# A change to a kernel

A Trainium2 kernel in raw Bass. Each change is traced through the code before it is run; then its result is given, and at the end why.

## The inputs

From the reference program:

~~~python
kernel_name = 'mk_xattn_ffn_d4_seqx_r8_77b4ba'
~~~

The reference program's inputs, by name, type and shape:

~~~text
x: float32 [16, 64, 512]
ctx_4096: float32 [16, 64, 512]
mask_1x1xSxS2_ff0: float32 [1, 1, 64, 64]
L0_xattn_Wq: float32 [64, 64]
L0_xattn_bq: float32 [64]
L0_xattn_Wk: float32 [64, 64]
L0_xattn_bk: float32 [64]
L0_xattn_Wv: float32 [64, 64]
L0_xattn_bv: float32 [64]
L0_xattn_Wo: float32 [64, 64]
L0_xattn_bo: float32 [64]
L0_ffn_A: float32 [8, 16, 512]
L0_ffn_B: float32 [8, 512, 16]
L0_ffn_Wr: float32 [8, 512]
L0_ffn_br: float32 [8]
L1_xattn_Wq: float32 [1536, 512]
L1_xattn_Wk: float32 [384, 512]
L1_xattn_Wv: float32 [384, 512]
L1_xattn_Wo: float32 [512, 1536]
L1_ffn_A: float32 [4, 16, 512]
L1_ffn_B: float32 [4, 512, 16]
L1_ffn_Wr: float32 [4, 512]
L2_xattn_q_proj_w: float32 [4096, 512]
L2_xattn_k_proj_w: float32 [1024, 512]
L2_xattn_v_proj_w: float32 [1024, 512]
L2_xattn_o_proj_w: float32 [512, 4096]
L2_xattn_q_norm_w: float32 [128]
L2_xattn_k_norm_w: float32 [128]
L2_ffn_W_base: float32 [512, 512]
L2_ffn_b_base: float32 [512]
L2_ffn_W_router: float32 [8, 512]
L2_ffn_b_router: float32 [8]
L2_ffn_lora_A: float32 [8, 512, 16]
L2_ffn_lora_B: float32 [8, 16, 512]
L3_xattn_Wq: float32 [512, 4096]
L3_xattn_Wk: float32 [512, 1024]
L3_xattn_Wv: float32 [512, 1024]
L3_xattn_Wo: float32 [4096, 512]
L3_xattn_q_norm_w: float32 [128]
L3_xattn_k_norm_w: float32 [128]
L3_ffn_weight_packed: int32 [4096, 32]
L3_ffn_weight_scales: float32 [4096]
L3_ffn_weight_zeros: float32 [4096]
L3_ffn_bias: float32 [512]
~~~

## The kernel

This version passes the check below. Parts that the changes do not touch are left out, as marked.

~~~python
from contextlib import ExitStack
import numpy as np
import concourse.bass as bass
from concourse import mybir
ALU = mybir.AluOpType
ACT = mybir.ActivationFunctionType
AX = mybir.AxisListType
F32 = mybir.dt.float32
F32R = mybir.dt.float32r
I32 = mybir.dt.int32
P = 128
D = 512
KD = D // P
B, S = 16, 64
T = B * S // P
HG = 4
NB = 2
W0 = 16
H0 = 8
PAD0 = W0 // 2
KW = D + W0
# ... lines 22 to 31 left out
        self.scale = float(d) ** -0.5
        self.steps = groups * T
        self.end = n0 + self.steps
        self.cols = HG * d + 2 * d
# ... lines 36 to 39 left out
class Experts:
    def __init__(self, experts, rank, dense, slot, c0):
        self.e, self.r, self.dense, self.slot, self.c0 = experts, rank, dense, slot, c0
        self.er = experts * rank
        self.cols = self.er + experts
def build(nc, a):
# ... lines 46 to 57 stand in the diff
        def at(name, shape, dt, offset):
            n = int(np.prod(shape[1:])) * 4
            return nc.alloc_sbuf_tensor_at(name, shape, dt, offset=offset), offset + (n + 31) // 32 * 32
        base = (used + 31) // 32 * 32
        X, o = at("x", [P, T, D], F32, base)
        HT_at = o
# ... lines 64 to 70 stand in the diff
            if s == 0:
                wo0_at = o
            wo_at = o
            WOh[s], o = at(f"wo_hi{s}", [P, HG, D], F32R, o)
            WOl[s], o = at(f"wo_lo{s}", [P, HG, D], F32R, o)
# ... lines 76 to 79 left out
        ident, o = at("ident", [P, P], F32, o)
        ident_r, o = at("ident_r", [P, P], F32R, o)
# ... lines 82 to 85 left out
        st, o = at("ln_stats", [P, T, 6], F32, o)
# ... lines 87 to 101 left out
        work = o
# ... lines 103 to 109 left out
        qT, o = at("qT", [P, HG * P], F32, o)
        kT, o = at("kT", [P, 2 * P], F32, o)
# ... lines 112 to 133 left out
        pair, o = at("pairs", [P, T, 8, 8], F32, o)
        pair2, o = at("pairs2", [P, T, 4, 4], F32, o)
        gates, o = at("gates", [P, T, 8], F32, o)
        assert o <= nc.sbuf_usable_end
        packed, o = at("packed", [P, 4, 256], I32, wo_at)
        low4, o = at("low4", [P, 4, 256], I32, o)
        wdq, o = at("w_dequant", [P, 4, 8, 32, 2], F32, o)
# ... lines 141 to 187 stand in the diff
        sems = {}
        def sem(name):
            if name not in sems:
                sems[name] = ctx.enter_context(nc.semaphore(name))
            return sems[name]
# ... lines 193 to 199 left out
        def prime(eng, who):
            for name in STEP[who]:
                eng.sem_inc(sem(name), START)
        def tile_of(H, k, t, s):
# ... lines 204 to 209 stand in the diff
            return ps["qT"] if t == 0 else ps[("y", "oT", "kT")[(t - 1) % 3]]
        def norm_bank(phase, t):
            if phase % 2:
                return ps[("q", "kv")[t % 2]]
            return ps[("s", "pT", "qT", "kT", "s", "pT", "s", "pT")[t]]
        @block.sync
        def _(sp):
            sp.dma_start(w0[:, :, :], a["w0"]).then_inc(sem("w0_in"), 16)
            sp.dma_start(b0[:, :], a["b0"]).then_inc(sem("b0_in"), 16)
            for h in range(T // 2):
# ... lines 220 to 226 stand in the diff
            sp.dma_start(knorm[:, :], a["knorm"]).then_inc(sem("small_in"), 16)
            sp.dma_start(rb[0][:, :], a["f0_rb"].partition_broadcast(P)).then_inc(sem("small_in"), 16)
            sp.dma_start(rb[1][:, :], a["f2_rb"].partition_broadcast(P)).then_inc(sem("small_in"), 16)
            sp.dma_start(tri[:, :], a["tri"].partition_broadcast(P)).then_inc(sem("small_in"), 16)
            sp.dma_start(bias[:, :], a["f2_bias"].partition_broadcast(P)).then_inc(sem("small_in"), 16)
            sp.dma_start(wsc[:, :, :], a["scales"].rearrange("(t p) g -> p t g", p=P)).then_inc(sem("small_in"), 16)
            sp.dma_start(wze[:, :, :], a["zeros"].rearrange("(t p) g -> p t g", p=P)).then_inc(sem("small_in"), 16)
            def load(c, k, src):
# ... lines 235 to 237 left out
                sp.dma_start(stage[c % 2][0:rows, 0:n], src).then_inc(sem(f"stage{c % 2}"), 16)
# ... lines 239 to 241 left out
            def load_group(l, g, name):
                for c in range(KD):
                    load(c, l.c0 + g * CHUNKS + c, a[name + "_qkv"][bass.ds(g, 1), c].rearrange("o p n -> (o p) n"))
                for c in range(2):
                    load(c, l.c0 + g * CHUNKS + KD + c,
# ... lines 247 to 258 stand in the diff
            load_experts(F1, a["f1_ar"])
            sp.wait_ge(sem("x_add"), L1.end)
            sp.dma_start(Bf[0:F1.er, :], a["f1_b"]).then_inc(sem("ff_in"), 16)
# ... lines 262 to 264 left out
            sp.wait_ge(sem("x_add"), L2.end)
            sp.dma_start(Bf[:, :], a["f2_b"]).then_inc(sem("ff_in"), 16)
# ... lines 267 to 269 left out
            sp.dma_start(bias[:, :], a["f3_bias"].partition_broadcast(P)).then_inc(sem("bias_in"), 16)
            sp.wait_ge(sem("y_mm"), L3.end - T)
            sp.dma_start(packed[:, :, :], a["packed"].rearrange("(t p) c -> p t c", p=P)).then_inc(sem("pk_in"), 16)
            for t in range(T):
                sp.wait_ge(sem("dense_add"), T + t + 1)
                sp.dma_start(a["out"][t * P:(t + 1) * P, :], X[:, t, :]).then_inc(sem("out"), 16)
            sp.wait_ge(sem("out"), 16 * T)
        @block.tensor
# ... lines 278 to 286 stand in the diff
                    pe.matmul(out, sh, mh, start=(k == 0), stop=False)
                    pe.matmul(out, sh, ml, start=False, stop=False)
                    last = pe.matmul(out, sl, mh, start=False, stop=(k == n - 1))
                return last
            def norm_T(phase, t):
# ... lines 292 to 296 left out
                for k in range(KD):
                    last = pe.transpose(bank[:, k * P:(k + 1) * P], xn[t % 2][:, k * P:(k + 1) * P], ident[:, :])
                last.then_inc(sem("ln_T"), 1)
            def windowed_attention():
                banks = ("q", "kv", "s", "qT", "kT", "pT")
                pe.wait_ge(sem("w0_in"), 16)
                for m in range(3 * T):
# ... lines 304 to 308 left out
                            pe.wait_ge(sem("v_ev"), (m - 6) // 2 + 1)
# ... lines 310 to 316 left out
                    pe.matmul(ps[banks[m % 6]][:, :], w0[:, j, :], moving, start=True, stop=True).then_inc(sem("l0_mm"), 1)
                def head_sums(w, h, m):
                    pe.wait_ge(sem("prod"), w * (T // 2) + (m + 1))
                    if m == 0:
                        pe.wait_ge(sem("dots_ev"), w + 1)
                    for e in range(2):
                        t = 2 * m + e
                        c = 32 * (t % 4)
# ... lines 325 to 401 stand in the diff
                wk = wdq[:, :, :, :, :].rearrange("p t g j e -> p t (g j e)")
                for o_ in range(4):
                    last = pe.transpose(bank[:, o_ * P:(o_ + 1) * P], wk[:, o_, k * P:(k + 1) * P], ident[:, :])
                last.then_inc(sem("wdq_T"), 1)
            def experts(f, phase, index, x_done, part=None):
                xf = index * T
                if f is None:
                    wh, wl, cols, n_dense = WQh[1], WQl[1], 0, T
                else:
                    wh, wl, cols, n_dense = WQh[f.slot], WQl[f.slot], f.cols, 0
# ... lines 412 to 431 left out
                def gates_T(h):
                    pe.wait_ge(sem("gated"), 2 * index + h + 1)
                    for j in range(4):
                        last = pe.transpose(ps[("qT", "kT")[h]][0:f.er, j * P:j * P + P],
# ... lines 436 to 488 left out
            def attention(l, phase, fill):
# ... lines 490 to 531 left out
                def transpose_p(n):
# ... lines 533 to 540 left out
                    else:
                        for hp in range(2):
                            last = pe.transpose(ps["pT"][:, hp * P:(hp + 1) * P], sc[:, hp * P:(hp + 1) * P],
                                                ident[:, :])
                    last.then_inc(sem("pT_mm"), 1)
                def values(n, v):
# ... lines 547 to 549 left out
                    if l.tiles == 2:
                        for b in range(NB):
                            c = slice(b * 2 * P, (b + 1) * 2 * P)
                            last = passes(ps["oT"][0:d, c], [(vh[v][:, b * d:(b + 1) * d], vl[v][:, b * d:(b + 1) * d],
                                                              pTh[:, c], pTl[:, c])])
                    else:
                        last = passes(ps["oT"][0:d, :], [(vh[v][:, 0:d], vl[v][:, 0:d], pTh[:, :], pTl[:, :])])
# ... lines 557 to 621 left out
                                fill[1]()
                project_out(l.end - 1, T - 1, slots[1], 0, spare=6)
# ... lines 624 to 629 stand in the diff
            attention(L1, 2, ahead(F1, 3, 1, L1.end))
            experts(F1, 3, 1, L1.end)
            attention(L2, 4, ahead(F2, 5, 2, L2.end))
            experts(F2, 5, 2, L2.end)
            attention(L3, 6, ahead(None, 7, 3, L3.end))
            experts(None, 7, 3, L3.end)
        @block.scalar
# ... lines 637 to 643 stand in the diff
            def copy(out, in_):
                return act.activation(out, in_, ACT.Copy)
            def cut_hi(c, k, out, rows, n, src_view=None):
# ... lines 647 to 650 left out
                copy(out, src).then_inc(sem("w_hi"), 1)
            def cut_experts(f, only=None):
                n = f.cols + (D if f.dense else 0)
                for c in range(KD) if only is None else (only,):
                    cut_hi(c, f.c0 + c, WQh[f.slot][:, c, 0:n], P, n)
# ... lines 656 to 663 left out
            def norm_x(phase, t):
# ... lines 665 to 667 left out
                act.activation(xn[t % 2][:, :], X[:, t, :], ACT.Identity, bias=shift[:, t:t + 1],
                               scale=rstd[:, t:t + 1]).then_inc(sem("ln_xn"), 1)
# ... lines 670 to 673 left out
            def windowed_attention():
                act.wait_ge(sem("b0_in"), 16)
                for m in range(3 * T):
# ... lines 677 to 679 left out
                        continue
                    dst = (q0[:, t, :], K0[:, t, PAD0:PAD0 + D])[j]
# ... lines 682 to 722 stand in the diff
                    act.wait_ge(sem("lr_mm"), index * T + max(t, 1) + 1)
                    copy(lr[:, t, 0:f.cols], lr_bank(t, f.cols)).then_inc(sem("lr_ev"), 1)
                def gate_exp(h):
                    if index < 2:
                        act.wait_ge(sem("gate_in"), 2 * index + h + 1)
# ... lines 728 to 732 left out
                         ps[("qT", "kT")[h]][0:f.er, :]).then_inc(sem("gT_ev"), 1)
# ... lines 734 to 766 left out
                copy(WQh[1][:, k, 0:D], ps[("qT", "kT", "s", "pT")[k]][:, :]).then_inc(sem("wdq_hi"), 1)
            def attention(l, f, phase):
                d = l.d
                def v_and_squares(n, v):
                    act.wait_ge(sem("kv_mm"), n + 1)
                    act.wait_ge(sem("av_mm"), n - 3)
                    kv = ps["kv"][:, 0:l.tiles * 2 * d].rearrange("p (j c) -> p j c", j=l.tiles)
# ... lines 774 to 786 left out
                         ps["qT"][0:d, :].rearrange("p (h b q) -> p h b q", h=HG, b=NB)).then_inc(sem("qT_ev"), 1)
                def exps(n):
                    act.wait_ge(sem("ssub"), n + 1)
                    act.activation(sc[:, 0:4 * l.keys], sc[:, 0:4 * l.keys], ACT.Exp,
                                   scale=1.0 if l.masked else l.scale).then_inc(sem("exp"), 1)
                def pT_out(n):
# ... lines 793 to 795 left out
                        copy(pTh[:, :], ps["pT"][:, :]).then_inc(sem("pT_hi"), 1)
                    else:
                        for b in range(NB):
                            last = copy(pTh[b * S:(b + 1) * S, b * 2 * P:(b + 1) * 2 * P],
# ... lines 800 to 805 left out
                def oT_out(n):
# ... lines 807 to 809 left out
                        copy(by_head(oTh), from_batch(ps["oT"])).then_inc(sem("oT_hi"), 1)
                        return
                    copy(by_head(oTh)[:, :, 0:3], from_batch(ps["oT"])[:, :, 0:3])
                    for c in range(3):
                        last = copy(oTh[d:P, c * P:(c + 1) * P].rearrange("p (b q) -> p b q", b=NB), tail_of(c))
# ... lines 815 to 885 left out
            def cut_ctx(c):
                act.wait_ge(sem("ctxT_in"), 16)
                copy(HTh[:, c, :, :, 0], ctxT[:, c, :].rearrange("p (b j) -> p b j", b=B)).then_inc(sem("ctx_hi"), 1)
            windowed_attention()
            norm_x(1, 0)
            norm_x(1, 1)
            for t in range(4):
# ... lines 893 to 899 stand in the diff
            experts(F0, 1, cuts)
# ... lines 901 to 912 left out
                    norm_x(7, t + 2)
        @block.gpsimd
        def _(pool):
            prime(pool, "pool")
            pool.sem_inc(sem("pair"), 4)
            pool.memset(mhalf[:, :], -0.5).then_inc(sem("mhalf"), 1)
            pool.wait_ge(sem("mhalf"), 1)
            def sub(out, in0, in1):
                return pool.tensor_tensor(out, in0, in1, ALU.subtract)
            def cut_lo(c, k, out, hi, rows, n, src_view=None):
# ... lines 923 to 926 left out
                sub(out, src, hi.bitcast(F32)).then_inc(sem("w_lo"), 1)
            def cut_experts(f, chunks=range(KD)):
                n = f.cols + (D if f.dense else 0)
                for c in chunks:
                    cut_lo(c, f.c0 + c, WQl[f.slot][:, c, 0:n], WQh[f.slot][:, c, 0:n], P, n)
# ... lines 932 to 987 left out
            def add_bias(phase, tiles):
                for t in tiles:
                    pool.wait_ge(sem("ln_xn"), phase * T + t + 1)
# ... lines 991 to 1018 stand in the diff
                sub(HTl[:, c, :, :, 0], ctxT[:, c, :].rearrange("p (b j) -> p b j", b=B),
                    HTh[:, c, :, :, 0].bitcast(F32)).then_inc(sem("ctx_lo"), 1)
# ... lines 1021 to 1046 left out
            pool.wait_ge(sem("bias_in"), 16)
            add_bias(7, range(T))
# ... lines 1049 to 1057 stand in the diff
                ins.then_inc(sem("dve_link"), 1)
                dve.wait_ge(sem("dve_link"), links[0])
            def sub(out, in0, in1):
                return dve.tensor_tensor(out, in0, in1, ALU.subtract)
            def stats(t):
                dve.bn_stats(st[:, t, :], X[:, t, :]).then_inc(sem("ln_st"), 1)
            def mean_var(phase, h):
                for t in range(4 * h, 4 * h + 4):
                    dve.wait_ge(sem("ln_st"), phase * T + t + 1)
                    dve.bn_aggr(mv[:, t, :], st[:, t, :]).then_inc(sem("ln_mv"), 1)
# ... lines 1068 to 1071 left out
            def windowed_attention():
                for pad in (K0, V0):
                    dve.memset(pad[:, :, 0:PAD0], 0.0)
                    dve.memset(pad[:, :, PAD0 + D:KW], 0.0).then_inc(sem("pads"), 1)
                dve.memset(mx0[:, :], -3.0e38).then_inc(sem("max_l0"), 1)
# ... lines 1077 to 1080 left out
                                      b0[:, 2:3], None, ALU.add).then_inc(sem("v_ev"), 1)
# ... lines 1082 to 1105 left out
                dve.wait_ge(sem("pads"), 2)
                dve.wait_ge(sem("l0_ev"), 2 * T)
# ... lines 1108 to 1114 stand in the diff
                    dve.tensor_tensor(pair_of[m][:, :, :], q0[:, tt, :], K0[:, tt, bass.ds(w, D)],
                                      ALU.mult).then_inc(sem("prod"), 1)
# ... lines 1117 to 1123 left out
                            if m == 0:
                                running_max(i * 2 + (h - 2))
# ... lines 1126 to 1192 stand in the diff
                dve.wait_ge(sem("lr_ev"), index * T + 4 * h + 4)
                if index == 0:
                    dve.wait_ge(sem("small_in"), SMALL)
                logits = lr[:, tt, f.er:f.er + e]
                over_e = lambda v: v[:, tt].unsqueeze(2).to_broadcast([P, 4, e])
                zv, ev, wv, gv = z[:, tt, 0:e], z2[:, tt, 0:e], z3[:, tt, 0:e], gates[:, tt, 0:e]
                pv, qv = pair[:, tt, 0:e, 0:e], pair2[:, tt, :, :]
# ... lines 1200 to 1250 left out
            def experts(f, phase):
                index = (phase - 1) // 2
                dense = (lambda *tiles: dense_add(0, tiles)) if f.dense else (lambda *tiles: None)
                def x_update(t):
                    dve.wait_ge(sem("ff_mm"), index * T + t + 1)
                    dve.tensor_tensor(X[:, t, :], X[:, t, :], ps[("oT", "y", "q", "kv")[t % 4]][:, :], ALU.add)\
                        .then_inc(sem("x_ff"), 1)
# ... lines 1258 to 1301 left out
                    kv = ps["kv"][:, 0:l.tiles * 2 * d].rearrange("p (j c) -> p j c", j=l.tiles)
# ... lines 1303 to 1320 left out
                    kv = ps["kv"][:, 0:l.tiles * 2 * d].rearrange("p (j c) -> p j c", j=l.tiles)[:, :, 0:d]
# ... lines 1322 to 1336 left out
                    src = ps["kT"][0:d, 0:l.tiles * P]
# ... lines 1338 to 1367 left out
                        sub(pTl[:, :], ps["pT"][:, :], pTh[:, :].bitcast(F32)).then_inc(sem("pT_lo"), 1)
# ... lines 1369 to 1379 left out
                        sub(by_head(oTl), from_batch(ps["oT"]), by_head(oTh).bitcast(F32)).then_inc(sem("oT_lo"), 1)
# ... lines 1381 to 1388 left out
                def x_update(n, t):
                    dve.wait_ge(sem("y_mm"), n + 1)
                    dve.tensor_tensor(X[:, t, :], X[:, t, :], ps["y"][:, :], ALU.add).then_inc(sem("x_add"), 1)
# ... lines 1392 to 1506 left out
def kernel(**inputs):
# ... lines 1508 to 1511 left out
    def pair_rows(w):
        out = np.zeros((P, P), w.dtype)
        out[:S, :S] = w.T
        out[S:, S:] = w.T
        return out
# ... lines 1517 to 1521 left out
    def group_out(wo, groups, d):
        w = wo.reshape(groups, HG, d, D)
        if HG * d == 3 * P:
            w = np.concatenate([w[:, 0:3], w[:, 3].reshape(groups, 3, P - d, D)], 2)
        return np.ascontiguousarray(w.transpose(0, 2, 1, 3).reshape(groups, P, -1))
    def rows(w):
        return np.ascontiguousarray(w.T.reshape(KD, P, -1))
# ... lines 1529 to 1538 stand in the diff
        "ctxT": np.ascontiguousarray(v["ctx_4096"].reshape(B * S, D).T.reshape(KD, P, B * S)),
        "mask": v["mask_1x1xSxS2_ff0"].reshape(S, S),
# ... lines 1541 to 1549 stand in the diff
        "f0_b": np.ascontiguousarray(v["L0_ffn_B"].transpose(0, 2, 1).reshape(P, D)),
        "f0_rb": v["L0_ffn_br"],
        "f1_ar": rows(np.concatenate([ranks(v["L1_ffn_A"]), v["L1_ffn_Wr"]], 0)),
        "f1_b": np.ascontiguousarray(v["L1_ffn_B"].transpose(0, 2, 1).reshape(64, D)),
# ... lines 1554 to 1579 left out
~~~

## The check

Each version is built for the chip and then run in the instruction-level simulator with its race detector on. The run must end, and the outputs must be finite and agree with the reference within bounds. A version can fail by a data race, a semaphore race, a deadlock, NaN or inf, wrong values, a read of memory that it has not written, or a refusal by the build. The simulator fills memory that was never written with NaN and refuses most reads of bytes that still belong to an earlier tile.

## Change 1, to the kernel above

~~~diff
--- before.py
+++ after.py
@@ -46,12 +46,26 @@
     L1 = Attention(4, 96, 2, None, False, 1, START, 4)
     L2 = Attention(8, 128, 1, 1e-5, True, 0, L1.end, L1.c0 + CHUNKS * 4 + 4)
     L3 = Attention(8, 128, 2, 1e-6, False, 1, L2.end, L2.c0 + CHUNKS * 8 + 4)
-    F0 = Experts(8, 16, False, 0, 0)
+    F0 = Experts(8, 16, False, 2, 0)
     F1 = Experts(4, 16, False, 1, L1.c0 + CHUNKS * 4)
     F2 = Experts(8, 16, True, 0, L2.c0 + CHUNKS * 8)
     SMALL = 16 * 10
-    SUMS = 6
-    SUM_AT = (7, 9, 13, 15, 16 + 1, 16 + 5)
+    HD = S // H0
+    RING = 6
+    steps0 = [(p, w) for p in range(2) for w in range(W0)]
+    direct = lambda p, w: w >= W0 - 2 or (p == 0 and w < 2)
+    added = []
+    pair_no, released = {}, []
+    for j, (p, w) in enumerate(steps0):
+        if direct(p, w) or w % 2 == 0:
+            added.append(j)
+        if not direct(p, w) and w % 2 == 0:
+            pair_no[j] = len(pair_no)
+    for j, (p, w) in enumerate(steps0):
+        if j in added:
+            released.append(("acc_mm", 4 * added.index(j) + 4))
+        else:
+            released.append(("pair", pair_no[j - 1] + 1))
     NORM0 = L1.steps
     with ExitStack() as ctx:
         used = nc.sbuf_usable_end - nc.sbuf_bytes_remaining
@@ -64,7 +78,7 @@
         HTh, o_e = at("hT_hi", [P, KD, B, S, 2], F32R, o)
         HTl, o = at("hT_lo", [P, KD, B, S, 2], F32R, o_e)
         w_at = o
-        WQh = [None, None]; WQl = [None, None]; WOh = [None, None]; WOl = [None, None]
+        WQh = [None] * 3; WQl = [None] * 3; WOh = [None, None]; WOl = [None, None]
         for s in range(2):
             WQh[s], o = at(f"wqkv_hi{s}", [P, KD, QC], F32R, o)
             WQl[s], o = at(f"wqkv_lo{s}", [P, KD, QC], F32R, o)
@@ -141,47 +155,36 @@
         assert o <= w_end
         wsc, o = at("w_scales", [P, 4, 8], F32, bias_at)
         wze, o = at("w_zeros", [P, 4, 8], F32, o)
-        dots, o = at("dots", [P, W0 + 1, D], F32, w_at)
-        ctxn, _ = at("ctxn", [P, T, D], F32, w_at)
+        WQh[2], o = at("f0_hi", [P, KD, F0.cols], F32R, w_at)
+        WQl[2], o = at("f0_lo", [P, KD, F0.cols], F32R, o)
+        ctxn, _ = at("ctxn", [P, T, D], F32, o)
+        o_bh, o = at("o_by_head", [P, HD, D], F32, o)
+        assert o <= wo0_at
+        ctxT, o = at("ctxT", [P, KD, B * S], F32, wo0_at)
+        v0_at = o
+        V0, o = at("v_padded", [P, T, KW], F32, o)
+        o_l0, _ = at("o_l0", [P, T, D], F32, o)
         K0, o = at("k_padded", [P, T, KW], F32, o)
-        V0, o = at("v_padded", [P, T, KW], F32, o)
         E0, o = at("head_sum", [P, 2, 32], F32, o)
-        ETr, o = at("head_spread", [P, T, P], F32R, o)
         w0, o = at("w_l0", [P, 4, P], F32, o)
         b0, o = at("b_l0", [P, 4], F32, o)
         assert o <= w_end
+        dots, o = at("dots", [P, W0, D], F32, HT_at)
+        Vb, o = at("v_by_head", [P, HD, KW], F32, o)
+        pairs_at = [o, o + 4 * 2 * D]
+        assert o + 2 * 4 * 2 * D <= w_at
         q0, o = at("q_l0", [P, T, D], F32, work)
-        mx0, o = at("max_l0", [P, D], F32, o)
-        rspread = [None, None]
-        spread_of = [None, None]
-        for s in range(2):
-            spread_of[s], o = at(f"head_spread_of{s}", [P, P], F32R, o)
-            rspread[s], o = at(f"rec_spread{s}", [P, D], F32, o)
-        pair_of = [None] * 4
-        for s in range(2):
-            pair_of[s], o = at(f"prods{s}", [P, 2, D], F32, o)
+        pairs_at += [o, o + 4 * 2 * D]
+        mx0, o = at("max_l0", [P, D], F32, o + 2 * 4 * 2 * D)
+        rec, o = at("rec_l0", [P, D], F32, o)
         assert o <= nc.sbuf_usable_end
-        ETs, o = at("head_spread_in", [P, T, P], F32, HT_at)
-        for s in range(2, 4):
-            pair_of[s], o = at(f"prods{s}", [P, 2, D], F32, o)
-        assert o <= w_at
+        pair_of = [at(f"prods{s}", [P, 2, D], F32, pairs_at[s])[0] for s in range(4)]
         qk_prod = [pair_of[t // 2][:, t % 2, :] for t in range(T)]
-        o = work
-        psumd = [None] * 4
-        for s in range(4):
-            psumd[s], o = at(f"prod_pair{s}", [P, D], F32, o)
-        rec, o = at("rec_l0", [P, D], F32, o)
-        rech, o = at("rec_hi", [P, D], F32R, o)
-        recl, o = at("rec_lo", [P, D], F32R, o)
-        ctxT, o = at("ctxT", [P, KD, B * S], F32, wo0_at)
-        assert o == wo0_at + 4 * KD * B * S and o >= w_at + 4 * (W0 + 1) * D
-        pv_prod = qk_prod[0:4] + [None] * 4
-        for s in range(4, 8):
-            pv_prod[s], o = at(f"pv_prod{s}", [P, D], F32, o)
-        o0, o = at("o_l0", [P, D], F32, o)
-        assert o <= w_at + 4 * (W0 + 1) * D + 4 * T * KW
-        eh = HTh.ap().rearrange("p k b j s -> p (k b j s)").rearrange("p (w t) -> p w t", w=W0)
-        el = HTl.ap().rearrange("p k b j s -> p (k b j s)").rearrange("p (w t) -> p w t", w=W0)
+        slot_bytes = 4 * 4 * D
+        prod_at = (work, work + slot_bytes, pairs_at[0], pairs_at[2], v0_at, v0_at + slot_bytes)
+        prod_of = [at(f"pv_prod{s}", [P, 4, D], F32, prod_at[s])[0] for s in range(RING)]
+        with nc.psum_tensor("ps_acc", [P, 4, 512], F32) as ps_acc:
+            pass
         ps = {}
         for name in ("q", "kv", "qT", "kT", "s", "pT", "oT", "y"):
             ps[name] = ctx.enter_context(nc.psum_tensor("ps_" + name, [P, 512], F32))
@@ -204,6 +207,11 @@
             return H[:, k, 2 * t:2 * t + 2, :, s].rearrange("p b j -> p (b j)")
         def row(t3, i):
             return t3[:, bass.ds(i, 1), :].rearrange("p a b -> p (a b)")
+        def bh_rows(t):
+            r = 32 * (t % 4) + 16 * (t // 4)
+            return slice(r, r + 16)
+        e_bank = lambda j: ps[("s", "pT", "oT")[j % 3]]
+        out_bank = lambda t: ps[("s", "pT", "oT", "y")[t % 4]]
         def lr_bank(t, cols):
             return ps["kT"][:, 256 * t:256 * t + cols] if t < 2 else ps[("s", "pT")[t % 2]][:, 0:cols]
         def dense_bank(t):
@@ -220,7 +228,6 @@
                 sp.dma_start(ctxn[:, 2 * h:2 * h + 2, :], a["ctx"][2 * h * P:2 * (h + 1) * P, :].rearrange("(t p) d -> p t d", p=P))\
                     .then_inc(sem(f"ctx_in{h}"), 16)
             sp.dma_start(E0[:, :, :], a["head_sum"]).then_inc(sem("e_in"), 16)
-            sp.dma_start(ETs[:, :, :], a["head_spread"]).then_inc(sem("e_in"), 16)
             sp.dma_start(ident[:, :], a["ident"]).then_inc(sem("small_in"), 16)
             sp.dma_start(mask[0:S, :], a["mask"]).then_inc(sem("small_in"), 16)
             sp.dma_start(mask[S:P, :], a["mask"]).then_inc(sem("small_in"), 16)
@@ -247,12 +254,22 @@
                          a[name + "_o"][bass.ds(g, 1), :, c * STG:c * STG + l.o_cols(c)].rearrange("o p n -> (o p) n"))
             for c in range(2):
                 load(c, F0.c0 + c, a["f0_ar"][c])
-            sp.wait_ge(sem("e_lo"), W0 // 2)
-            sp.wait_ge(sem("e_lo_odd"), W0 // 2)
-            sp.dma_start(ctxT[:, :, :], a["ctxT"].rearrange("k p t -> p k t")).then_inc(sem("ctxT_in"), 16)
+            sp.wait_ge(sem("pads"), 2)
+            for t in range(T):
+                sp.wait_ge(sem("v_ev"), t + 1)
+                for k in range(4):
+                    sp.dma_start(Vb[bh_rows(t), 2 * k:2 * k + 2, :], V0[32 * k:32 * k + 32, t, :]).then_inc(sem("vb_in"), 16)
             for c in range(2, KD):
                 load(c, F0.c0 + c, a["f0_ar"][c])
-            sp.wait_ge(sem("x_l0"), T + 1)
+            sp.dma_start(ctxT[:, :, :], a["ctxT"].rearrange("k p t -> p k t")).then_inc(sem("ctxT_in"), 16)
+            for k in range(3):
+                if k < 2:
+                    sp.wait_ge(sem("o_first"), k + 1)
+                else:
+                    sp.wait_ge(sem("o_last"), 1)
+                for t in range(T):
+                    sp.dma_start(o_l0[32 * k:32 * k + 32, t, :], o_bh[bh_rows(t), 2 * k:2 * k + 2, :]).then_inc(sem(f"o_in{t}"), 16)
+            sp.wait_ge(sem("x_l0"), T)
             sp.dma_start(Bf[:, :], a["f0_b"]).then_inc(sem("ff_in"), 16)
             for g in range(0, L1.groups):
                 load_group(L1, g, "l1")
@@ -278,9 +295,6 @@
         def _(pe):
             prime(pe, "pe")
             pe.sem_inc(sem("sum_mm"), 4)
-            pe.sem_inc(sem("spread_mm"), 2 * W0)
-            pe.sem_inc(sem("windowsum_mm"), 3)
-            pe.sem_inc(sem("y_l0"), 1)
             def passes(out, groups):
                 n = len(groups)
                 for k, (sh, sl, mh, ml) in enumerate(groups):
@@ -325,77 +339,46 @@
                         last = pe.matmul(ps[("y", "oT")[h]][c:c + 32, :], E0[:, t // 4, :], qk_prod[t],
                                          start=(t < 4), stop=(t >= 4))
                     last.then_inc(sem("sum_mm"), 1)
-                pe.wait_ge(sem("e_in"), 32)
+                pe.wait_ge(sem("e_in"), 16)
                 for i in range(0, W0 // 2):
                     for h in range(2):
                         for m in range(T // 2):
                             head_sums(i * 2 + h, h, m)
                 pe.wait_ge(sem("dots_ev"), W0 + 2)
-                banks = ("q", "kv", "qT", "kT")
-                def spread(t, h, u):
-                    j = t * W0 + u
-                    pe.wait_ge(sem("pv"), j + 1)
-                    pe.matmul(ps[banks[u % 4]][:, :], spread_of[h][:, :], eh[:, u, :], start=True, stop=False)
-                    pe.matmul(ps[banks[u % 4]][:, :], spread_of[h][:, :], el[:, u, :], start=False,
-                              stop=True).then_inc(sem("spread_mm"), 1)
-                def windowsum(t, h, k):
-                    if k == 0:
-                        pe.wait_ge(sem("o_l0"), t + 1)
-                    if k % 3 == 2:
-                        pe.wait_ge(sem("quad"), t * 2 + (k // 3 + 1))
+                def add_products(j):
+                    p, w = steps0[j]
+                    if direct(p, w):
+                        pe.wait_ge(sem("pv"), j + 1)
                     else:
-                        pe.wait_ge(sem("pair"), t * (W0 // 2) + (k // 3 * 4 + k % 3 + 5))
-                    pe.matmul(ps[("s", "pT")[h]][:, :], ident[:, :], psumd[k % 3][:, :], start=(k == 0),
-                              stop=(k == SUMS - 1), skip_group_check=True).then_inc(sem("windowsum_mm"), 1)
-                def weight_sum():
-                    for w in range(W0):
-                        pe.wait_ge(sem(("e_lo", "e_lo_odd")[w % 2]), w // 2 + 1)
-                        for part, last in ((eh, False), (el, w == W0 - 1)):
-                            ins = pe.matmul(ps["oT"][:, :], ident_r[:, :], part[:, w, :],
-                                            start=(w == 0 and part is eh), stop=last)
-                    ins.then_inc(sem("e_sum"), 1)
-                def rec_spread(t, h):
-                    pe.wait_ge(sem("rec_lo"), 1)
-                    pe.wait_ge(sem("rspread_ev"), t + 1)
-                    pe.matmul(ps["y"][:, :], spread_of[h][:, :], rech[:, :], start=True, stop=False)
-                    pe.matmul(ps["y"][:, :], spread_of[h][:, :], recl[:, :], start=False, stop=True)\
-                        .then_inc(sem("rspread_mm"), 1)
+                        pe.wait_ge(sem("pair"), pair_no[j] + 1)
+                    for d in range(4):
+                        if j == W0:
+                            pe.wait_ge(sem("acc_ev"), d + 1)
+                        pe.matmul(ps_acc[:, d, :], ident[:, :], prod_of[j % RING][:, d, :], start=(w == 0),
+                                  stop=(w == W0 - 1), skip_group_check=True).then_inc(sem("acc_mm"), 1)
+                def weight_sum(w):
+                    pe.wait_ge(sem("e_exp"), w + 1)
+                    pe.matmul(ps["y"][:, :], ident[:, :], dots[:, w, :], start=(w == 0), stop=(w == W0 - 1),
+                              skip_group_check=True).then_inc(sem("e_sum"), 1)
                 def out(t):
-                    pe.wait_ge(sem("o_l0"), t + 3)
-                    pe.wait_ge(sem("x_l0"), t + 1)
-                    pe.matmul(ps["oT"][:, :], w0[:, 3, :], o0[:, :], start=True, stop=True).then_inc(sem("y_l0"), 1)
-                pe.wait_ge(sem("e_cast"), 2)
-                weight_sum()
-                for i in range(0, T // 2):
-                    for h in range(2):
-                        t = i * 2 + h
-                        pe.wait_ge(sem("spread_of"), t + 1)
-                        for u in range(W0):
-                            spread(t, h, u)
-                            if u in SUM_AT:
-                                windowsum(t, h, SUM_AT.index(u))
-                            elif u + W0 in SUM_AT and h == 1:
-                                windowsum(t - 1, 0, SUM_AT.index(u + W0))
-                            elif u + W0 in SUM_AT:
-                                if i > 0:
-                                    windowsum(t - 1, 1, SUM_AT.index(u + W0))
-                            if u == W0 - 2:
-                                rec_spread(t, h)
-                            if u == 11 and h == 1:
-                                out(t - 1)
-                            elif u == 11:
-                                if i > 0:
-                                    out(t - 1)
-                windowsum(T - 1, 1, SUMS - 2)
-                pe.wait_ge(sem("pair"), T * (W0 // 2) + 3)
-                pe.matmul(ps["pT"][:, :], ident[:, :], psumd[2][:, :], start=False, stop=False, skip_group_check=True)
-                pe.wait_ge(sem("last_pair"), 1)
-                pe.matmul(ps["pT"][:, :], ident[:, :], psumd[3][:, :], start=False, stop=True, skip_group_check=True)\
-                    .then_inc(sem("windowsum_mm"), 1)
-                pe.wait_ge(sem("pv"), T * W0 + 2)
+                    pe.wait_ge(sem(f"o_in{t}"), 64)
+                    if t >= 4:
+                        pe.wait_ge(sem("x_l0"), t - 3)
+                    pe.matmul(out_bank(t)[:, :], w0[:, 3, :], o_l0[:, t, :], start=True, stop=True).then_inc(sem("y_l0"), 1)
+                pe.wait_ge(sem("small_in"), SMALL)
+                pe.wait_ge(sem("e_cast"), 1)
+                for j in added:
+                    if j == W0:
+                        for w in range(W0 // 2, W0):
+                            weight_sum(w)
+                    add_products(j)
+                    if j < W0 and added.index(j) < W0 // 2:
+                        weight_sum(added.index(j))
+                pe.wait_ge(sem("rec"), 1)
+                for t in range(T):
+                    out(t)
                 norm_T(1, 0)
                 norm_T(1, 1)
-                out(T - 1)
             def dequantised_T(k):
                 pe.wait_ge(sem("wdq"), 2)
                 bank = ps[("qT", "kT", "s", "pT")[k]]
@@ -624,6 +607,7 @@
             windowed_attention()
             for t in range(2, 4):
                 norm_T(1, t)
+            pe.wait_ge(sem("x_l0"), T)
             experts(F0, 1, 0, 0)
             def ahead(*of):
                 return [(lambda k=k: experts(*of, part=k)) for k in range(2)]
@@ -637,7 +621,6 @@
         def _(act):
             prime(act, "act")
             act.sem_inc(sem("dots_ev"), 2)
-            act.sem_inc(sem("rspread_ev"), 1)
             for h in range(T // 2):
                 act.dma_start(X[:, 2 * h:2 * h + 2, :], a["x"][2 * h * P:2 * (h + 1) * P, :].rearrange("(t p) d -> p t d", p=P))\
                     .then_inc(sem(f"x_in{h}"), 16)
@@ -682,41 +665,44 @@
                     act.wait_ge(sem("l0_mm"), m + 1)
                     act.activation(dst, ps[("q", "kv", "s", "qT", "kT", "pT")[m % 6]][:, :], ACT.Identity, bias=b0[:, j:j + 1])\
                         .then_inc(sem("l0_ev"), 1)
-                act.wait_ge(sem("e_in"), 32)
-                copy(ETr[:, :, :], ETs[:, :, :]).then_inc(sem("e_cast"), 1)
-                def dots_out(w, h):
+                def dots_out(w):
                     act.wait_ge(sem("sum_mm"), w * (T // 2) + (T // 2 + 4))
-                    copy(row(dots, w + 1), ps[("y", "oT")[h]][:, :]).then_inc(sem("dots_ev"), 1)
-                for i in range(0, W0 // 2):
-                    for h in range(2):
-                        dots_out(i * 2 + h, h)
-                act.wait_ge(sem("small_in"), SMALL)
-                copy(ident_r[:, :], ident[:, :]).then_inc(sem("e_cast"), 1)
-                act.wait_ge(sem("e_cast"), 1)
-                for i in range(0, W0 // 2):
-                    for h in range(2):
-                        w = i * 2 + h
-                        act.wait_ge(sem("e_sub"), w + 1)
-                        act.activation(row(dots, w + 1), row(dots, w + 1), ACT.Exp, scale=float(S // H0) ** -0.5)\
-                            .then_inc(sem("e_exp"), 1)
-                    for h in range(2):
-                        w = i * 2 + h
-                        act.wait_ge(sem("e_exp"), w + 1)
-                        copy(row(eh, w), row(dots, w + 1)).then_inc(sem("e_hi"), 1)
-                for i in range(0, T // 2):
-                    for h in range(2):
-                        t = i * 2 + h
-                        act.wait_ge(sem("spread_mm"), t * W0 + W0)
-                        copy(spread_of[h][:, :], row(ETr, t)).then_inc(sem("spread_of"), 1)
-                        if h == 0:
-                            act.wait_ge(sem("rec"), 1)
-                            if i > T // 2 - 2:
-                                cut_experts(F0)
-                            if i < 1:
-                                copy(rech[:, :], rec[:, :]).then_inc(sem("rec_hi"), 1)
-                        act.wait_ge(sem("rspread_mm"), t + 1)
-                        act.wait_ge(sem("o_l0"), t + 1)
-                        copy(rspread[h][:, :], ps["y"][:, :]).then_inc(sem("rspread_ev"), 1)
+                    copy(dots[:, w, :], ps[("y", "oT")[w % 2]][:, :]).then_inc(sem("dots_ev"), 1)
+                def exp_of(w, out):
+                    return act.activation(out, dots[:, w, :], ACT.Exp, scale=float(HD) ** -0.5)
+                def first_weights(w):
+                    if w < 6:
+                        act.wait_ge(sem("e_sub"), w // 2 + 1)
+                    else:
+                        act.wait_ge(sem("e_sub_pool"), w - 5)
+                    if w >= 3:
+                        act.wait_ge(sem("pv"), w - 2)
+                    exp_of(w, e_bank(w)[:, :]).then_inc(sem("e_ps"), 1)
+                    exp_of(w, dots[:, w, :]).then_inc(sem("e_exp"), 1)
+                def second_weights(w):
+                    act.wait_ge(sem("e_exp"), w + 1)
+                    act.wait_ge(sem("pv"), W0 + w - 2)
+                    copy(e_bank(W0 + w)[:, :], dots[:, w, :]).then_inc(sem("e_ps"), 1)
+                def acc_out(d):
+                    act.wait_ge(sem("acc_mm"), 4 * (added.index(W0) - 1) + d + 1)
+                    copy(o_bh[:, d, :], ps_acc[:, d, :]).then_inc(sem("acc_ev"), 1)
+                for w in range(W0):
+                    dots_out(w)
+                    if w == 2:
+                        act.wait_ge(sem("small_in"), SMALL)
+                        copy(ident_r[:, :], ident[:, :]).then_inc(sem("e_cast"), 1)
+                    if 4 <= w < 4 + KD:
+                        cut_experts(F0, w - 4)
+                for w in range(W0):
+                    first_weights(w)
+                for w in range(W0):
+                    if w == 3:
+                        for d in range(4):
+                            acc_out(d)
+                    second_weights(w)
+                act.wait_ge(sem("o_last"), 2)
+                for t in range(T):
+                    act.dma_start(o_l0[96:128, t, :], o_bh[bh_rows(t), 6:8, :]).then_inc(sem(f"o_in{t}"), 16)
             def experts(f, phase, cuts):
                 index = (phase - 1) // 2
                 def low_rank(t):
@@ -893,7 +879,7 @@
                 norm_hi(1, t)
                 if t < 2:
                     norm_x(1, t + 2)
-            act.wait_ge(sem("x_l0"), T + 1)
+            act.wait_ge(sem("x_l0"), T)
             cuts = cuts_of(L1, (0, 0, 2, 2, 2))
             cuts[0] = [lambda: cut_ctx(0), lambda: cut_ctx(1)]
             cuts[1] = [lambda: cut_ctx(2), lambda: cut_ctx(3)]
@@ -991,28 +977,25 @@
                     pool.tensor_tensor(X[:, t, :], X[:, t, :], bias[:, :], ALU.add).then_inc(sem("bias_add"), 1)
             norm_rstd(0, 0)
             norm_rstd(0, 1)
-            for i in range(0, W0 // 2):
-                pool.wait_ge(sem("e_hi"), i * 2 + 1)
-                sub(row(el, i * 2), row(dots, i * 2 + 1), row(eh, i * 2).bitcast(F32)).then_inc(sem("e_lo"), 1)
-            def pair_sum(i, h):
-                pool.wait_ge(sem("pv"), (i * 4 + h) * 2 + 6)
-                pool.wait_ge(sem("windowsum_mm"), i * 3 + min(h + 1, 3))
-                pool.tensor_tensor(psumd[h][:, :], pv_prod[2 * h][:, :], pv_prod[2 * h + 1][:, :], ALU.add)\
-                    .then_inc(sem("pair"), 1)
-            def pairs(first, end):
-                for i in range(first, end):
-                    for h in range(4):
-                        pair_sum(i, h)
-                    pool.wait_ge(sem("pair"), i * 4 + 8)
-                    pool.tensor_tensor(psumd[2][:, :], psumd[2][:, :], psumd[3][:, :], ALU.add).then_inc(sem("quad"), 1)
-            pairs(0, 12)
-            cut_experts(F0, (0, 1))
-            pairs(12, 14)
-            cut_experts(F0, (2, 3))
+            cut_experts(F0)
+            pool.wait_ge(sem("max_l0"), W0 + 1)
+            for w in range(6, W0):
+                sub(dots[:, w, :], dots[:, w, :], mx0[:, :]).then_inc(sem("e_sub_pool"), 1)
+            def pair_sum(j):
+                pool.wait_ge(sem("pv"), j + 2)
+                even, odd = prod_of[j % RING], prod_of[j % RING + 1]
+                pool.tensor_tensor(even[:, :, :], even[:, :, :], odd[:, :, :], ALU.add).then_inc(sem("pair"), 1)
+            def over_sum(k):
+                pool.wait_ge(sem("acc_ev"), 2 * k + 2)
+                pool.wait_ge(sem("rec"), 1)
+                oo = o_bh[:, 2 * k:2 * k + 2, :]
+                pool.tensor_tensor(oo, oo, rec[:, :].unsqueeze(1).to_broadcast([P, 2, D]), ALU.mult).then_inc(sem("o_first"), 1)
+            for j in pair_no:
+                if j == W0 + 10:
+                    over_sum(0)
+                    over_sum(1)
+                pair_sum(j)
             norm_rstd(1, 0)
-            pairs(14, 2 * T - 1)
-            for h in range(3):
-                pair_sum(2 * T - 1, h)
             norm_rstd(1, 1)
             def cut_ctx(c):
                 pool.wait_ge(sem("ctx_hi"), c + 1)
@@ -1049,9 +1032,6 @@
         @block.vector
         def _(dve):
             prime(dve, "dve")
-            dve.sem_inc(sem("pv"), 4)
-            dve.sem_inc(sem("o_l0"), 2)
-            dve.sem_inc(sem("x_l0"), 1)
             links = [0]
             def link(ins):
                 links[0] += 1
@@ -1108,7 +1088,7 @@
                 def running_max(w):
                     dve.wait_ge(sem("dots_ev"), w + 3)
                     dve.wait_ge(sem("max_l0"), w + 1)
-                    dve.tensor_tensor(mx0[:, :], mx0[:, :], row(dots, w + 1), ALU.max).then_inc(sem("max_l0"), 1)
+                    dve.tensor_tensor(mx0[:, :], mx0[:, :], dots[:, w, :], ALU.max).then_inc(sem("max_l0"), 1)
                 def products(w, m):
                     dve.wait_ge(sem("sum_mm"), w * (T // 2) + (m + 1))
                     tt = slice(2 * m, 2 * m + 2)
@@ -1126,67 +1106,48 @@
                 running_max(W0 - 2)
                 dve.wait_ge(sem("dots_ev"), W0 + 2)
                 dve.wait_ge(sem("max_l0"), W0)
-                dve.tensor_tensor(mx0[:, :], mx0[:, :], dots[:, W0, :], ALU.max).then_inc(sem("max_l0"), 1)
+                dve.tensor_tensor(mx0[:, :], mx0[:, :], dots[:, W0 - 1, :], ALU.max).then_inc(sem("max_l0"), 1)
                 dve.wait_ge(sem("max_l0"), W0 + 1)
-                for w in range(0, W0, 2):
-                    sub(dots[:, w + 1:w + 3, :], dots[:, w + 1:w + 3, :],
-                        mx0[:, :].unsqueeze(1).to_broadcast([P, 2, D])).then_inc(sem("e_sub"), 2)
-                for w in range(1, W0, 2):
-                    dve.wait_ge(sem("e_hi"), w + 1)
-                    sub(el[:, w, :], dots[:, w + 1, :], eh[:, w, :].bitcast(F32)).then_inc(sem("e_lo_odd"), 1)
-                banks = ("q", "kv", "qT", "kT")
-                def weighted(t, u):
-                    j = t * W0 + u
-                    dve.wait_ge(sem("spread_mm"), j + (1 + 2 * W0))
-                    dve.wait_ge(sem("pair"), t * (W0 // 2) + (u // 2 + 1))
-                    dve.tensor_tensor(pv_prod[u % 8][:, :], ps[banks[u % 4]][:, :],
-                                      V0[:, bass.ds(t, 1), u:u + D].rearrange("p a b -> p (a b)"), ALU.mult)\
-                        .then_inc(sem("pv"), 1)
-                def over_sum(t, h):
-                    dve.wait_ge(sem("windowsum_mm"), t * SUMS + (SUMS + 3))
-                    dve.wait_ge(sem("rspread_ev"), t + 2)
+                for w in range(0, 6, 2):
+                    sub(dots[:, w:w + 2, :], dots[:, w:w + 2, :],
+                        mx0[:, :].unsqueeze(1).to_broadcast([P, 2, D])).then_inc(sem("e_sub"), 1)
+                def weighted(j):
+                    p, w = steps0[j]
+                    dve.wait_ge(sem("e_ps"), j + 1)
+                    if j >= RING:
+                        name, count = released[j - RING]
+                        dve.wait_ge(sem(name), count)
+                    dve.tensor_tensor(prod_of[j % RING][:, :, :], e_bank(j)[:, :].unsqueeze(1).to_broadcast([P, 4, D]),
+                                      Vb[:, 4 * p:4 * p + 4, w:w + D], ALU.mult).then_inc(sem("pv"), 1)
+                def over_sum(k):
+                    dve.wait_ge(sem("acc_mm"), 4 * (len(added) - 1) + 2 * k + 2)
+                    dve.tensor_tensor(o_bh[:, 4 + 2 * k:6 + 2 * k, :], ps_acc[:, 2 * k:2 * k + 2, :],
+                                      rec[:, :].unsqueeze(1).to_broadcast([P, 2, D]), ALU.mult).then_inc(sem("o_last"), 1)
+                def x_update(t):
                     dve.wait_ge(sem("y_l0"), t + 1)
-                    dve.tensor_tensor(o0[:, :], ps[("s", "pT")[h]][:, :], rspread[h][:, :], ALU.mult)\
-                        .then_inc(sem("o_l0"), 1)
-                def x_update(t):
-                    dve.wait_ge(sem("y_l0"), t + 2)
-                    dve.scalar_tensor_tensor(row(X, t), ps["oT"][:, :], b0[:, 3:4], row(X, t), ALU.add, ALU.add)\
+                    dve.scalar_tensor_tensor(X[:, t, :], out_bank(t)[:, :], b0[:, 3:4], X[:, t, :], ALU.add, ALU.add)\
                         .then_inc(sem("x_l0"), 1)
                 def stats_l0(t):
-                    dve.wait_ge(sem("x_l0"), t + 2)
-                    dve.bn_stats(row(st, t), row(X, t)).then_inc(sem("ln_st"), 1)
-                def tile(t, h, first=False):
-                    for u in range(W0):
-                        weighted(t, u)
-                        if u == 7 and not first:
-                            over_sum(t - 1, 1 - h)
-                        elif u == 12 and not first:
-                            x_update(t - 1)
-                        elif u == 14 and not first:
+                    dve.wait_ge(sem("x_l0"), t + 1)
+                    stats(t)
+                dve.wait_ge(sem("vb_in"), 16 * 4 * T)
+                for j in range(2 * W0):
+                    weighted(j)
+                    if j == W0 + 6:
+                        dve.wait_ge(sem("e_sum"), W0)
+                        dve.reciprocal(rec[:, :], ps["y"][:, :]).then_inc(sem("rec"), 1)
+                dve.wait_ge(sem("rec"), 1)
+                over_sum(0)
+                over_sum(1)
+                for h in range(2):
+                    for t in range(4 * h, 4 * h + 4):
+                        x_update(t)
+                        if t % 4:
                             stats_l0(t - 1)
-                        elif u == 6 and first:
-                            dve.wait_ge(sem("e_sum"), 1)
-                            dve.reciprocal(rec[:, :], ps["oT"][:, :]).then_inc(sem("rec"), 1)
-                            dve.wait_ge(sem("rec_hi"), 1)
-                            sub(recl[:, :], rec[:, :], rech[:, :].bitcast(F32)).then_inc(sem("rec_lo"), 1)
-                tile(0, 0, first=True)
-                tile(1, 1)
-                for i in range(1, T // 4 + 1):
-                    for h in range(2):
-                        tile(i * 2 + h, h)
-                mean_var(1, 0)
-                for i in range(T // 4 + 1, T // 2):
-                    for h in range(2):
-                        tile(i * 2 + h, h)
-                dve.wait_ge(sem("pv"), T * W0 + 4)
-                dve.wait_ge(sem("quad"), 2 * T - 1)
-                dve.tensor_tensor(psumd[3][:, :], pv_prod[6][:, :], pv_prod[7][:, :], ALU.add).then_inc(sem("last_pair"), 1)
-                over_sum(T - 1, 1)
+                    stats_l0(4 * h + 3)
+                    mean_var(1, h)
                 norm_lo(1, 0)
                 norm_lo(1, 1)
-                x_update(T - 1)
-                stats_l0(T - 1)
-                mean_var(1, 1)
             def gating(f, index, h, meanwhile=lambda: None):
                 e = f.e
                 tt = slice(4 * h, 4 * h + 4)
@@ -1529,10 +1490,14 @@
     ranks = lambda w: w.reshape(-1, D)
     c = np.arange(P)
     head = np.zeros((P, 2, 32), f32)
-    spread = np.zeros((P, T, P), f32)
-    for t in range(T):
-        head[c, t // 4, t // 4 * 16 + c // 8] = 1.0
-        spread[t % 4 * 32 + t // 4 * 16 + c // 8, t, c] = 1.0
+    for j in range(2):
+        head[c, j, j * 16 + c // 8] = 1.0
+    bh, dd = c // 8, c % 8
+    by_head = np.empty(P, int)
+    by_head[dd // 2 * 32 + bh * 2 + dd % 2] = c
+    w0 = {n: pair_rows(v["L0_xattn_W" + n]) for n in "qkvo"}
+    b0 = {n: np.tile(v["L0_xattn_b" + n], 2) for n in "qkvo"}
+    w0["v"], b0["v"], w0["o"] = w0["v"][:, by_head], b0["v"][by_head], w0["o"][by_head]
     arrays = {
         "x": v["x"].reshape(B * S, D),
         "ctx": v["ctx_4096"].reshape(B * S, D),
@@ -1541,9 +1506,8 @@
         "ident": np.eye(P, dtype=f32),
         "tri": np.tril(np.ones((4, 4), f32), -1).reshape(16),
         "head_sum": head,
-        "head_spread": spread,
-        "w0": np.ascontiguousarray(np.stack([pair_rows(v["L0_xattn_W" + n]) for n in "qkvo"], 1)),
-        "b0": np.ascontiguousarray(np.stack([np.tile(v["L0_xattn_b" + n], 2) for n in "qkvo"], 1)),
+        "w0": np.ascontiguousarray(np.stack([w0[n] for n in "qkvo"], 1)),
+        "b0": np.ascontiguousarray(np.stack([b0[n] for n in "qkvo"], 1)),
         "knorm": np.ascontiguousarray(np.stack([v["L2_xattn_q_norm_w"], v["L2_xattn_k_norm_w"],
                                                 v["L3_xattn_q_norm_w"], v["L3_xattn_k_norm_w"]], 1)),
         "f0_ar": rows(np.concatenate([ranks(v["L0_ffn_A"]), v["L0_ffn_Wr"]], 0)),
~~~

### Trace

1. Inventory, in diff order.
 - Constants: F0 moves to slot 2; `steps0`, `direct`, `added`, `pair_no`, `released`, `RING = 6`.
 - SBUF: `WQh[2]`, `WQl[2]`, `o_bh`, `o_l0`, `Vb`, `dots`, `prod_of`; PSUM: `ps_acc`, `e_bank`, `out_bank`.
 - SP: `Vb` DMAs (`vb_in`), `ctxT` moved, `o_l0` DMAs (`o_in{t}`), `x_l0` count.
 - PE: primes of `spread_mm`, `windowsum_mm`, `y_l0` removed; `add_products`, `weight_sum`, `out` rewritten.
 - ACT: `rspread_ev` prime removed; `first_weights`, `second_weights`, `acc_out`, and a share of the `o_l0` DMAs.
 - Pool: `pair_sum` rewritten, `over_sum` and subtractions added; `quad` gone.
 - DVE: primes of `pv`, `o_l0`, `x_l0` removed; `weighted`, `over_sum`, `x_update` rewritten.
 - Host: V and O weights permuted by `by_head`; `head_spread` dropped.

2. Space. `dots` 32768 + `Vb` 8*528*4 = 16896 + two pair buffers 8192 = 57856, inside HT's 2*32768 = 65536. `WQh[2]` and `WQl[2]` take 2*2176 = 4352; `o_bh` adds 16384 for 20736. The limit `wo0_at` depends on `QC`, whose definition is left out; L2's columns are 4*128 + 256 = 768, and with that value one slot's Q pair is 24576. At work, q0 16384 + 8192 + 4096 is below the old chain. The sums fit for that `QC`.

3. Overlays. Slots 0 and 1 lie on q0, slot 2 on pair buffers 0 and 1, slot 3 on pair buffers 2 and 3, slots 4 and 5 on V0 (16384 of 16896 bytes). V0 is read by the `Vb` DMAs, and `dve.wait_ge(sem("vb_in"), 16 * 4 * T)` asks for all 32 DMAs before the first product. `o_l0` lies on K0, last read by DVE's products; the DMAs wait on `o_first` or `o_last`, both after DVE's `rec`. These close.

4. Layout. V0 row 32k + 2*bh + e holds channel dd = 2k+e, so `Vb[bh_rows(t), 2*k:2*k+2]` receives head rows at 32*(t%4) + 16*(t//4) + bh, the rows in which `head_sums` leaves its dots. `w0["o"][by_head]` undoes the permutation. The DMA pairs [16, 2, 528] with [32, 528], equal in element order; the Trainium skill does not say whether the builder takes unequal shapes.

5. PSUM. `ps_acc` is released before q, kv, qT and kT are taken; reuse of those four banks is builder behaviour not printed. With reuse, `add_products` starts after DVE's `pv`, hence after the layer-0 evacuations, and `norm_T(1, 0)` follows `o_in`, hence `over_sum`. `acc_out(d)` waits for 4*9+d+1, since `added.index(16)` is 10; the j == 16 matmuls wait for `acc_ev`. ACT, PE and DVE are kept apart on these banks.

6. Weight path. `first_weights(5)` waits `e_sub` 3, which is what three DVE subtractions give; `first_weights(6)` waits `e_sub_pool` 1. `e_bank(j)` is reused after `pv` j-2, meaning product j-3 is done, provided `pv` starts at 0. `dve.sem_inc(sem("pv"), 4)` is removed, so it does. `second_weights(0)` waits `pv` 14, product 13. Closes.

7. Primes versus new counts. Removed: `pv`, `o_l0`, `x_l0`, `spread_mm`, `windowsum_mm`, `y_l0`, `rspread_ev`. Kept: `sum_mm` 4 and `dots_ev` 2, whose waits (`W0 + 2`, `w + 3`) still carry the offset. The Pool block's opening still reads `pool.sem_inc(sem("pair"), 4)`; no hunk touches it, since the hunks go from 893 to 991 on either side. Do the new `pair` waits carry an offset of 4?

8. They do not. `pair_no` is {2:0, 4:1, 6:2, 8:3, 10:4, 12:5, 16:6, ...}. PE waits `pe.wait_ge(sem("pair"), pair_no[j] + 1)`: j = 2 wants 1, j = 4 wants 2, j = 6 wants 3, j = 8 wants 4. The semaphore holds 4 once Pool has started, before any `pair_sum`. The old waits had the offset (`k // 3 * 4 + k % 3 + 5`); the new ones dropped it.

9. First trip on PE. `add_products(0)` waits `pv` 1, then `weight_sum(0)` waits `e_exp` 1. `add_products(1)` waits `pv` 2, then `weight_sum(1)` waits `e_exp` 2. `add_products(2)` takes the pair branch: `pair` is already 4 and the wait for 1 passes. PE reads `prod_of[2][:, d, :]` with only products 0 and 1 known finished.

10. Other accesses of slot 2: DVE's `weighted(2)` writes it and increments `pv` to 3, and Pool's `pair_sum(2)`, after `pv` 4, rewrites it in place and increments `pair` to 5. Does another wait order PE behind these? `e_exp` 2 comes from ACT's `first_weights(1)`, which depends on `e_sub` and not on product 2. `acc_ev` arises only at j == 16. So nothing orders PE's read after DVE's write or Pool's sum. Nor does DVE's product 2 wait for PE, since j < RING has no release wait. The pair is unordered in both directions on every schedule.

11. The fault repeats. At j = 16, PE wants `pair` 7, reached after three true sums instead of seven. On DVE, `released[3]` is ("pair", 1), so `weighted(9)` may overwrite slot 3 while Pool still reads it in `pair_sum(2)`. The four-count lead runs through both passes.

12. Does an earlier stop pre-empt it? Slot 2 already holds layer-0 products from pair buffers 0 and 1, so the early read meets finite written bytes and not NaN; but until DVE's product 2 they still belong to an earlier tile, and the simulator may refuse a read that comes before it. All `pair` increments come from Pool, the prime's `sem_inc` first and those of the sums after it, so no mixed-increment case arises. The early waits cannot block, so no deadlock comes from them.

13. Remaining places. `o_in{t}` receives three SP DMAs and one ACT DMA and is waited at the full 64. `out(t)` for t >= 4 waits `x_l0` t-3, update t-4 of the same bank. `weighted(22)` precedes the `e_sum` 16 wait, and PE issues all sixteen sums before add 16. No cycle appears.

14. Weighing: shapes and the PSUM alias are open but look intended. The stale prime of 4 on `pair` is certain on every schedule. Forecast: the race detector reports PE's read of product slot 2 against DVE's write or Pool's in-place sum; wrong sums would be the result without the detector.

Verdict before the run: it fails with a data race (chance of passing: 4 in 100).

### Result

The version failed with a data race.

~~~text
RaceCondition: Single-core race (core 0)
READ(pv_prod2_144) without proper synchronization with prior op WRITE(pv_prod2_144) which is DVE instruction #123, but this READ is only synchronized with DVE instructions through #122.
Prior Instruction I-19378 : DVE TensorTensor wait:S[e_ps]>=3 out=[dt.float32@pv_prod2_144_set:[[2048, 128], [1, 2048]]] in=[dt.float32@ps_oT_set:[[512, 128], [0, 4], [1, 512]], dt.float32@v_by_head_134_set+2:[[4224, 128], [528, 4], [1, 512]]] op=AluOpType.mult  update:S[pv]++1
Current Instruction I-818 :  PE Matmult wait:S[pair]>=1 out=[dt.float32@ps_acc_set:[[2048, 128], [1, 512]]] in=[dt.float32@pv_prod2_144_set:[[2048, 128], [1, 512]], dt.float32@ident_62_set:[[128, 128], [1, 128]]] start_tensor_calc=False stop_tensor_calc=False tile_size=(128, 128) tile_position=(0, 0)  update:S[acc_mm]++1
~~~

## Trying a fix

Steps 7 to 10 found this. I-818 is the PE matmul reading `pv_prod2_144` behind `S[pair]>=1`; I-19378 is DVE's product 2, whose update takes `pv` to 3. Pool's prime of 4 meets that wait already. Dropping the prime corrects both PE's waits and DVE's `released` counts.

~~~diff
--- before.py
+++ after.py
@@ -901,5 +901,4 @@
         def _(pool):
             prime(pool, "pool")
-            pool.sem_inc(sem("pair"), 4)
             pool.memset(mhalf[:, :], -0.5).then_inc(sem("mhalf"), 1)
             pool.wait_ge(sem("mhalf"), 1)
~~~

With `pair` starting at 0, PE's add of j = 2 follows Pool's first sum, which follows `pv` 4; DVE's reuse of slot 3 waits for the same sum. The waits now bind: Pool's `over_sum` at j = 26 needs `rec`, which needs only `weighted(22)` and sums Pool has already made, so no cycle appears. Left-out lines, the PSUM alias and the overlays could still hide a second fault. Chance of passing: 79 in 100.

The patched version passed the check.

The run confirms the deletion as the cure: it passed, though not on a chip. The same line mends DVE's `released` waits, and nothing of the change is given up; only the early starts that the fault allowed are gone. One phrase of the forecast is too narrow: `rec` does not need "only `weighted(22)`" and sums; it also waits for PE's weight sums through `dve.wait_ge(sem("e_sum"), W0)`. The guess of another hidden fault found none in this check.

## Why change 1 failed

The rule comes from the code: a count must be reachable only after the increments it stands for. The Trainium skill's big-picture page supplies the background that engines run in parallel and meet only through semaphores. Before the change the waits carried the head start in their own counts, such as `k // 3 * 4 + k % 3 + 5`.

The result on a chip could be wrong: nothing holds PE until product 2 and the pair sum have landed, so a stale slot or an unsummed product can enter the accumulation. Not run on a chip.

The trace in hindsight. The forecast was right, and steps 7 to 10 decided it. Recounted: `added.index(16)` is 10, and j = 16 wants `pair` 7, which the head start grants after three sums.

The second fault in step 11, `weighted(9)` overwriting slot 3 under `pair_sum(2)`, is absent from the patched version, since the same deletion removes the lead; it was not reported separately.

Step 2 rested on a guessed `QC`, step 4 left the unequal DMA shapes open, and step 5 left the reuse of the `ps_acc` banks open. The patched version leaves all three as they are and passes the check.

To carry over. When a change touches the primes of a semaphore or the waits on it, list every prime, kept or removed, and recount each wait against the primes that remain: here one kept prime of 4 satisfied waits that start at 1.
